# A change to a kernel

A Trainium2 kernel in Tile. Each change is traced through the code before it is run; then its result is given, and at the end why.

## The inputs

From the reference program:

~~~python
kernel_name = 'mk_seq_postln_d1_jaxref_r8_3449e5'
~~~

The reference program's inputs, by name, type and shape:

~~~text
L0_attn_x: float32 [2, 1024, 256]
L0_attn_Wq: float32 [256, 256]
L0_attn_Wk: float32 [256, 64]
L0_attn_Wv: float32 [256, 64]
L0_attn_Wo: float32 [256, 256]
L0_ffn_router_w: float32 [8, 256]
L0_ffn_gate_up_proj: float32 [8, 256, 1024]
L0_ffn_down_proj: float32 [8, 512, 256]
L0_ffn_shared_gate_w: float32 [256, 512]
L0_ffn_shared_up_w: float32 [256, 512]
L0_ffn_shared_down_w: float32 [512, 256]
~~~

## The kernel

This version passes the check below.

~~~python
from contextlib import ExitStack
import concourse.bass as bass
import concourse.tile as tile
from concourse import mybir
from concourse.bass import ts
from concourse.masks import make_identity
from concourse._compat import with_exitstack
F32 = mybir.dt.float32
AF = mybir.ActivationFunctionType
ALU = mybir.AluOpType
AX = mybir.AxisListType
PSUM = bass.MemoryType.PSUM
P = 128
N_HEAD = 16
N_KV = 4
REP = N_HEAD // N_KV
HD = 16
PAD = 32
EPS = 1e-5
LOWEST = -3.4e38
MASKED = -3.0e38
def alibi_slopes():
    start = 2.0 ** (-(2.0 ** (-(4 - 3))))
    return [start * start**i for i in range(N_KV)]
@with_exitstack
def attn_moe_postln_kernel(
    ctx: ExitStack,
    tc: tile.TileContext,
    x: bass.AP,
    Wq: bass.AP,
    Wk: bass.AP,
    Wv: bass.AP,
    Wo: bass.AP,
    router_w: bass.AP,
    gate_up: bass.AP,
    down: bass.AP,
    sh_gate: bass.AP,
    sh_up: bass.AP,
    sh_down: bass.AP,
    out: bass.AP,
):
    nc = tc.nc
    B, T, C = x.shape
    E, _, F2 = gate_up.shape
    FF = F2 // 2
    KC = C // P
    FC = FF // P
    QT = T // P
    NTT = B * QT
    TB = 512
    TPB = TB // P
    scale = 1.0 / HD**0.5
    x_t = x.flatten_outer_dims().rearrange("(n p) c -> p n c", p=P)
    out_t = out.flatten_outer_dims().rearrange("(n p) c -> p n c", p=P)
    const = ctx.enter_context(tc.tile_pool(name="const", bufs=1))
    wpool = ctx.enter_context(tc.tile_pool(name="experts", bufs=2))
    stat = ctx.enter_context(tc.tile_pool(name="stat", bufs=4))
    xs = const.tile([P, NTT, C], F32, tag="xs", name="xs")
    wq_raw = const.tile([P, KC, C], F32, tag="wq_raw", name="wq_raw")
    wk_raw = const.tile([P, KC, N_KV * HD], F32, tag="wk_raw", name="wk_raw")
    wv_sb = const.tile([P, KC, N_KV * HD], F32, tag="wv", name="wv_sb")
    wo_pad = const.tile([P, REP, C], F32, tag="wo_pad", name="wo_pad")
    rw_raw = const.tile([E, C], F32, tag="rw_raw", name="rw_raw")
    nc.sync.dma_start(out=xs[:, 0:4, :], in_=x_t[:, 0:4, :])
    nc.scalar.dma_start(out=wk_raw, in_=Wk.rearrange("(c p) n -> p c n", p=P))
    nc.scalar.dma_start(out=wv_sb, in_=Wv.rearrange("(c p) n -> p c n", p=P))
    nc.scalar.dma_start(out=wq_raw, in_=Wq.rearrange("(c p) n -> p c n", p=P))
    for i in range(4, NTT, 4):
        nc.sync.dma_start(out=xs[:, i : i + 4, :], in_=x_t[:, i : i + 4, :])
    nc.gpsimd.memset(wo_pad, 0.0)
    for g in range(N_KV):
        nc.sync.dma_start(
            out=wo_pad[g * PAD : g * PAD + HD, :, :],
            in_=Wo[g * REP * HD : (g + 1) * REP * HD, :].rearrange("(r d) n -> d r n", d=HD),
        )
    nc.sync.dma_start(out=rw_raw, in_=router_w)
    def load_expert(e):
        wgu = wpool.tile([P, KC, F2], F32, tag="wgu", name=f"wgu_{e}")
        wd = wpool.tile([P, FC, C], F32, tag="wd", name=f"wd_{e}")
        if e < 0:
            nc.sync.dma_start(out=wgu[:, :, :FF], in_=sh_gate.rearrange("(c p) f -> p c f", p=P))
            nc.sync.dma_start(out=wgu[:, :, FF:], in_=sh_up.rearrange("(c p) f -> p c f", p=P))
            nc.sync.dma_start(out=wd, in_=sh_down.rearrange("(c p) n -> p c n", p=P))
        else:
            nc.sync.dma_start(out=wgu, in_=gate_up[e].rearrange("(c p) f -> p c f", p=P))
            nc.sync.dma_start(out=wd, in_=down[e].rearrange("(c p) n -> p c n", p=P))
        return wgu, wd
    weights = {e: load_expert(e) for e in (-1, 0)}
    ident = const.tile([P, P], F32, tag="ident", name="ident")
    make_identity(nc, ident)
    neg_half = const.tile([P, 1], F32, tag="neg_half", name="neg_half")
    nc.gpsimd.memset(neg_half, -0.5)
    wq_pad = const.tile([P, KC, N_HEAD, PAD], F32, tag="wq_pad", name="wq_pad")
    wk_pad = const.tile([P, KC, N_KV, REP, PAD], F32, tag="wk_pad", name="wk_pad")
    nc.gpsimd.memset(wk_pad, 0.0)
    nc.gpsimd.memset(wq_pad, 0.0)
    for c in range(KC):
        nc.vector.tensor_copy(
            wk_pad[:, c, :, :, 0:HD],
            wk_raw[:, c, :]
            .rearrange("p (g d) -> p g d", d=HD)
            .unsqueeze(2)
            .broadcast_to([P, N_KV, REP, HD]),
        )
        nc.vector.tensor_copy(
            wq_pad[:, c, :, 0:HD], wq_raw[:, c, :].rearrange("p (h d) -> p h d", d=HD)
        )
    bias = const.tile([P, N_KV, T], F32, tag="bias", name="bias")
    for g, slope in enumerate(alibi_slopes()):
        nc.gpsimd.iota(
            bias[:, g, :],
            [[1, T]],
            base=-(T - P),
            channel_multiplier=-1,
            allow_small_or_imprecise_dtypes=True,
        )
        nc.vector.tensor_scalar_mul(bias[:, g, :], bias[:, g, :], slope)
        nc.gpsimd.affine_select(
            out=bias[:, g, :],
            in_=bias[:, g, :],
            pattern=[[-1, T]],
            compare_op=ALU.is_ge,
            fill=MASKED,
            base=T - P,
            channel_multiplier=1,
        )
    sel = const.tile([E, E, P], F32, tag="sel", name="sel")
    nc.gpsimd.memset(sel, 1.0)
    nc.gpsimd.affine_select(
        out=sel,
        in_=sel,
        pattern=[[-1, E], [0, P]],
        compare_op=ALU.is_equal,
        fill=0.0,
        base=0,
        channel_multiplier=1,
    )
    iota_e = const.tile([P, E], F32, tag="iota_e", name="iota_e")
    nc.gpsimd.iota(
        iota_e, [[1, E]], base=0, channel_multiplier=0, allow_small_or_imprecise_dtypes=True
    )
    x1T = const.tile([P, KC, NTT * P], F32, tag="x1T", name="x1T")
    rwT = const.tile([P, KC, E], F32, tag="rwT", name="rwT")
    logits = const.tile([P, NTT, E], F32, tag="logits", name="logits")
    scT = const.tile([E, NTT * P], F32, tag="scT", name="scT")
    def layernorm(t):
        st = stat.tile([P, nc.vector.BN_STATS_DIM], F32, tag="bn", name="bn")
        mv = stat.tile([P, nc.vector.BN_AGGR_DIM], F32, tag="mv", name="mv")
        rstd = stat.tile([P, 1], F32, tag="rstd", name="rstd")
        nc.vector.bn_stats(st, t)
        nc.vector.bn_aggr(mv, st)
        nc.vector.tensor_scalar_add(rstd, mv[:, 1:2], EPS)
        nc.gpsimd.tensor_tensor(rstd, rstd, neg_half, ALU.pow)
        nc.vector.tensor_scalar(t, t, mv[:, 0:1], rstd, ALU.subtract, ALU.mult)
    with (
        tc.tile_pool(name="xT", bufs=1) as xTp,
        tc.tile_pool(name="qk", bufs=1) as qkp,
        tc.tile_pool(name="vp", bufs=2) as vp,
        tc.tile_pool(name="prob", bufs=2) as pp,
        tc.tile_pool(name="probT", bufs=4) as ptp,
        tc.tile_pool(name="y", bufs=2) as yp,
        tc.tile_pool(name="ps_s", bufs=2, space=PSUM) as ps_s,
        tc.tile_pool(name="ps_t", bufs=2, space=PSUM) as ps_t,
        tc.tile_pool(name="ps_y", bufs=1, space=PSUM) as ps_y,
        tc.tile_pool(name="ps_m", bufs=1, space=PSUM) as ps_m,
    ):
        rps = ps_m.tile([P, KC, E], F32, tag="m", name="rps")
        for c in range(KC):
            nc.tensor.transpose(rps[:, c, :], rw_raw[:, ts(c, P)], ident[:E, :E])
        nc.vector.tensor_copy(rwT, rps)
        for b in range(B):
            xT = xTp.tile([P, KC, T], F32, tag="xT", name=f"xT_{b}")
            for c in range(KC):
                for i in range(0, QT, 4):
                    tp = ps_t.tile([P, 4, P], F32, tag="t", name="xtp")
                    for j in range(4):
                        nc.tensor.transpose(tp[:, j, :], xs[:, b * QT + i + j, ts(c, P)], ident)
                    nc.any.tensor_copy(
                        out=xT[:, c, i * P : (i + 4) * P], in_=tp.rearrange("p a b -> p (a b)")
                    )
            qT, kT = [], []
            for g in range(N_KV):
                kTg = qkp.tile([P, T], F32, tag=f"kT{g}", name=f"kT{g}_{b}")
                qTg = qkp.tile([P, T], F32, tag=f"qT{g}", name=f"qT{g}_{b}")
                for i in range(0, T, 512):
                    for dst, w, s in (
                        (kTg, wk_pad[:, :, g].rearrange("p c r d -> p c (r d)"), None),
                        (
                            qTg,
                            wq_pad[:, :, g * REP : (g + 1) * REP].rearrange("p c r d -> p c (r d)"),
                            scale,
                        ),
                    ):
                        pj = ps_t.tile([P, 512], F32, tag="t", name="pj")
                        for c in range(KC):
                            nc.tensor.matmul(
                                pj,
                                lhsT=w[:, c, :],
                                rhs=xT[:, c, i : i + 512],
                                start=(c == 0),
                                stop=(c == KC - 1),
                            )
                        if s is None:
                            nc.vector.tensor_copy(dst[:, i : i + 512], pj)
                        else:
                            nc.scalar.activation(dst[:, i : i + 512], pj, AF.Copy, scale=s)
                qT.append(qTg)
                kT.append(kTg)
            v = vp.tile([P, QT, N_KV, PAD], F32, tag="v", name=f"v_{b}")
            nc.gpsimd.memset(v, 0.0)
            for i in range(QT):
                pv = ps_t.tile([P, N_KV, HD], F32, tag="t", name="pv")
                for c in range(KC):
                    nc.tensor.matmul(
                        pv.rearrange("p g d -> p (g d)"),
                        lhsT=xT[:, c, ts(i, P)],
                        rhs=wv_sb[:, c, :],
                        start=(c == 0),
                        stop=(c == KC - 1),
                    )
                nc.vector.tensor_copy(v[:, i, :, 0:HD], pv)
            for qt in range(QT):
                W = (qt + 1) * P
                tt = b * QT + qt
                sums = stat.tile([P, REP, N_KV], F32, tag="sums", name="sums")
                yT = ps_y.tile([P, REP, P], F32, tag="y", name="yT")
                for g in range(N_KV):
                    prob = pp.tile([P, REP, T], F32, tag="prob", name="prob")
                    mx = stat.tile([P, REP], F32, tag="mx", name="mx")
                    for r in range(REP):
                        rows = slice(r * PAD, (r + 1) * PAD)
                        s_ps = ps_s.tile([P, T], F32, tag="s", name="s_ps")
                        for k0 in range(0, W, 512):
                            k1 = min(W, k0 + 512)
                            nc.tensor.matmul(
                                s_ps[:, k0:k1],
                                lhsT=qT[g][rows, ts(qt, P)],
                                rhs=kT[g][rows, k0:k1],
                                start=True,
                                stop=True,
                            )
                        nc.vector.tensor_tensor_reduce(
                            out=prob[:, r, :W],
                            in0=s_ps[:, :W],
                            in1=bias[:, g, T - W : T],
                            scale=1.0,
                            scalar=LOWEST,
                            op0=ALU.add,
                            op1=ALU.max,
                            accum_out=mx[:, r : r + 1],
                        )
                    nmx = stat.tile([P, REP], F32, tag="nmx", name="nmx")
                    nc.vector.tensor_scalar_mul(nmx, mx, -1.0)
                    for r in range(REP):
                        nc.scalar.activation(
                            prob[:, r, :W],
                            prob[:, r, :W],
                            AF.Exp,
                            bias=nmx[:, r : r + 1],
                            accum_out=sums[:, r, g : g + 1],
                        )
                    for kt in range(qt + 1):
                        tp = ps_t.tile([P, REP, P], F32, tag="t", name="ptp")
                        for r in range(REP):
                            nc.tensor.transpose(tp[:, r, :], prob[:, r, ts(kt, P)], ident)
                        pT = ptp.tile([P, REP, P], F32, tag="pT", name="pT")
                        if kt % 2 == 0:
                            nc.scalar.copy(pT, tp)
                        else:
                            nc.vector.tensor_copy(pT, tp)
                        nc.tensor.matmul(
                            yT[g * PAD : (g + 1) * PAD].rearrange("p r q -> p (r q)"),
                            lhsT=v[:, kt, g, :],
                            rhs=pT.rearrange("p r q -> p (r q)"),
                            start=(kt == 0),
                            stop=(kt == qt),
                        )
                rs = stat.tile([P, REP, N_KV], F32, tag="rs", name="rs")
                nc.vector.reciprocal(rs, sums)
                rb = yp.tile([P, REP, N_KV, PAD], F32, tag="rb", name="rb")
                nc.vector.tensor_copy(rb, rs.unsqueeze(3).broadcast_to([P, REP, N_KV, PAD]))
                r_ps = ps_m.tile([P, REP, P], F32, tag="m", name="r_ps")
                for r in range(REP):
                    nc.tensor.matmul(
                        r_ps[:, r, :],
                        lhsT=rb[:, r].rearrange("p g d -> p (g d)"),
                        rhs=ident,
                        start=True,
                        stop=True,
                    )
                r_sb = yp.tile([P, REP, P], F32, tag="r_sb", name="r_sb")
                nc.scalar.copy(r_sb, r_ps)
                y_sb = yp.tile([P, REP, P], F32, tag="y_sb", name="y_sb")
                nc.vector.tensor_mul(y_sb, yT, r_sb)
                o_ps = ps_m.tile([P, C], F32, tag="m", name="o_ps")
                for r in range(REP):
                    nc.tensor.matmul(
                        o_ps,
                        lhsT=y_sb[:, r, :],
                        rhs=wo_pad[:, r, :],
                        start=(r == 0),
                        stop=(r == REP - 1),
                    )
                nc.vector.tensor_add(xs[:, tt, :], xs[:, tt, :], o_ps)
                layernorm(xs[:, tt, :])
                tp = ps_m.tile([P, KC, P], F32, tag="m", name="x1tp")
                for c in range(KC):
                    nc.tensor.transpose(tp[:, c, :], xs[:, tt, ts(c, P)], ident)
                nc.scalar.copy(x1T[:, :, ts(tt, P)], tp)
                lg = ps_m.tile([P, E], F32, tag="m", name="lg")
                for c in range(KC):
                    nc.tensor.matmul(
                        lg,
                        lhsT=x1T[:, c, ts(tt, P)],
                        rhs=rwT[:, c, :],
                        start=(c == 0),
                        stop=(c == KC - 1),
                    )
                nc.vector.tensor_copy(logits[:, tt, :], lg)
            lgb = logits[:, b * QT : (b + 1) * QT, :]
            full = [P, QT, E]
            top = stat.tile([P, QT], F32, tag="top", name="top")
            nc.vector.tensor_reduce(top, lgb, AX.X, ALU.max)
            cand = stat.tile(full, F32, tag="cand", name="cand")
            nc.vector.tensor_tensor(cand, lgb, top.unsqueeze(2).broadcast_to(full), ALU.is_equal)
            nc.vector.tensor_scalar_mul(cand, cand, -float(E))
            nc.vector.tensor_add(cand, cand, iota_e.unsqueeze(1).broadcast_to(full))
            first = stat.tile([P, QT], F32, tag="first", name="first")
            nc.vector.tensor_reduce(first, cand, AX.X, ALU.min)
            nc.vector.tensor_tensor(cand, cand, first.unsqueeze(2).broadcast_to(full), ALU.is_equal)
            sig = stat.tile([P, QT], F32, tag="sig", name="sig")
            nc.scalar.activation(sig, top, AF.Sigmoid)
            nc.vector.tensor_mul(cand, cand, sig.unsqueeze(2).broadcast_to(full))
            for i in range(0, QT, 4):
                tp = ps_m.tile([E, 4, P], F32, tag="m", name="sctp")
                for j in range(4):
                    nc.tensor.matmul(
                        tp[:, j, :], lhsT=cand[:, i + j, :], rhs=ident, start=True, stop=True
                    )
                t0 = (b * QT + i) * P
                nc.vector.tensor_copy(scT[:, t0 : t0 + 4 * P], tp.rearrange("e a b -> e (a b)"))
    with (
        tc.tile_pool(name="xr", bufs=2) as xrp,
        tc.tile_pool(name="h", bufs=2) as hp,
        tc.tile_pool(name="act", bufs=3) as actp,
        tc.tile_pool(name="ps_gu", bufs=2, space=PSUM) as ps_gu,
        tc.tile_pool(name="ps_b", bufs=1, space=PSUM) as ps_b,
        tc.tile_pool(name="ps_d", bufs=2, space=PSUM) as ps_d,
    ):
        for e in range(-1, E):
            if e not in weights:
                weights[e] = load_expert(e)
            wgu, wd = weights[e]
            for tb in range(NTT * P // TB):
                xin = x1T[:, :, ts(tb, TB)]
                if e >= 0:
                    sc_ps = ps_b.tile([P, TB], F32, tag="b", name="sc_ps")
                    nc.tensor.matmul(
                        sc_ps, lhsT=sel[:, e, :], rhs=scT[:, ts(tb, TB)], start=True, stop=True
                    )
                    xr = xrp.tile([P, KC, TB], F32, tag="xr", name="xr")
                    nc.vector.tensor_mul(
                        xr, xin, sc_ps.unsqueeze(1).broadcast_to([P, KC, TB])
                    )
                    xin = xr
                h = hp.tile([P, FC, TB], F32, tag="h", name="h")
                for f in range(FC):
                    gp = ps_gu.tile([P, TB], F32, tag="g", name="gp")
                    up = ps_gu.tile([P, TB], F32, tag="u", name="up")
                    for dst, off in ((gp, 0), (up, FF)):
                        for c in range(KC):
                            nc.tensor.matmul(
                                dst,
                                lhsT=wgu[:, c, off + f * P : off + (f + 1) * P],
                                rhs=xin[:, c, :],
                                start=(c == 0),
                                stop=(c == KC - 1),
                            )
                    sg = actp.tile([P, TB], F32, tag="sg", name="sg")
                    nc.scalar.activation(sg, gp, AF.Silu)
                    nc.vector.tensor_mul(h[:, f, :], sg, up)
                for i in range(0, TPB, 2):
                    dp = ps_d.tile([P, 2, C], F32, tag="d", name="dp")
                    for j in range(2):
                        for f in range(FC):
                            nc.tensor.matmul(
                                dp[:, j, :],
                                lhsT=h[:, f, ts(i + j, P)],
                                rhs=wd[:, f, :],
                                start=(f == 0),
                                stop=(f == FC - 1),
                            )
                    t0 = tb * TPB + i
                    nc.vector.tensor_add(xs[:, t0 : t0 + 2, :], xs[:, t0 : t0 + 2, :], dp)
                    if e == E - 1:
                        for j in range(2):
                            layernorm(xs[:, t0 + j, :])
                        nc.sync.dma_start(
                            out=out_t[:, t0 : t0 + 2, :], in_=xs[:, t0 : t0 + 2, :]
                        )
_INS = [
    "L0_attn_x",
    "L0_attn_Wq",
    "L0_attn_Wk",
    "L0_attn_Wv",
    "L0_attn_Wo",
    "L0_ffn_router_w",
    "L0_ffn_gate_up_proj",
    "L0_ffn_down_proj",
    "L0_ffn_shared_gate_w",
    "L0_ffn_shared_up_w",
    "L0_ffn_shared_down_w",
]
_OUTS = [((2, 1024, 256), "float32")]
def kernel(**inputs):
    import numpy as _np
    import concourse.bacc as _bacc
    import concourse.tile as _tile
    from concourse import mybir as _mybir
    from concourse.bass_utils import run_bass_kernel_spmd as _run
    nc = _bacc.Bacc("TRN2", target_bir_lowering=False, num_devices=1)
    arrays, args = {}, []
    for name in _INS:
        a = _np.ascontiguousarray(inputs[name])
        arrays[f"in_{name}_dram"] = a
        args.append(
            nc.dram_tensor(
                f"in_{name}_dram", a.shape, _mybir.dt.from_np(a.dtype), kind="ExternalInput"
            ).ap()
        )
    for i, (shape, dtype) in enumerate(_OUTS):
        dt = _mybir.dt.from_np(_np.dtype(dtype))
        args.append(nc.dram_tensor(f"out_{i}_dram", shape, dt, kind="ExternalOutput").ap())
    with _tile.TileContext(nc) as tc:
        attn_moe_postln_kernel(tc, *args)
    r = _run(nc, [arrays], core_ids=[0])
    got = tuple(r.results[0][f"out_{i}_dram"] for i in range(len(_OUTS)))
    return got[0]
~~~

## The check

Each version is built for the chip and then run in the instruction-level simulator with its race detector on. The run must end, and the outputs must be finite and agree with the reference within bounds. A version can fail by a data race, a semaphore race, a deadlock, NaN or inf, wrong values, a read of memory that it has not written, or a refusal by the build. The simulator fills memory that was never written with NaN and refuses most reads of bytes that still belong to an earlier tile. Tile gives a tile its slot at its first write; tiles of one tag take their slots in the order in which the code first writes them, while other ready work may be reordered; a deadlock over slots is found when the kernel is built. The race detector takes semaphore waits and drains, with what follows from them, as order. Queue order serves between TensorE's matmuls and transposes, except in the row-tile case below; on another engine it does not order a compute instruction's write after an earlier compute instruction's read, whatever the distance. It also counts as data races, when nothing orders them, two engines on one PSUM bank and 32-partition quadrant, reads included; two matmuls from different row tiles of one tiling mode into one bank and quadrant; and two Pool instructions in which different Q7 cores both read or both write the same 16 partitions, the cores being counted from each operand's start partition. A wait on an engine's compute instruction covers its earlier compute instructions. Most reads of SBUF or PSUM bytes last written under another tensor's name are refused, padding included.

## Change 1, to the kernel above

~~~diff
--- before.py
+++ after.py
@@ -16,8 +16,10 @@
 REP = N_HEAD // N_KV
 HD = 16
 PAD = 32
+ROW_POS = 0
+ROW_MAX = 1
+ROW_HEAD = 16
 EPS = 1e-5
-LOWEST = -3.4e38
 MASKED = -3.0e38
 def alibi_slopes():
     start = 2.0 ** (-(2.0 ** (-(4 - 3))))
@@ -49,6 +51,7 @@
     NTT = B * QT
     TB = 512
     TPB = TB // P
+    HALF = N_KV // 2
     scale = 1.0 / HD**0.5
     x_t = x.flatten_outer_dims().rearrange("(n p) c -> p n c", p=P)
     out_t = out.flatten_outer_dims().rearrange("(n p) c -> p n c", p=P)
@@ -59,20 +62,15 @@
     wq_raw = const.tile([P, KC, C], F32, tag="wq_raw", name="wq_raw")
     wk_raw = const.tile([P, KC, N_KV * HD], F32, tag="wk_raw", name="wk_raw")
     wv_sb = const.tile([P, KC, N_KV * HD], F32, tag="wv", name="wv_sb")
-    wo_pad = const.tile([P, REP, C], F32, tag="wo_pad", name="wo_pad")
+    wo_sb = const.tile([P, KC, C], F32, tag="wo", name="wo_sb")
     rw_raw = const.tile([E, C], F32, tag="rw_raw", name="rw_raw")
     nc.sync.dma_start(out=xs[:, 0:4, :], in_=x_t[:, 0:4, :])
     nc.scalar.dma_start(out=wk_raw, in_=Wk.rearrange("(c p) n -> p c n", p=P))
+    nc.scalar.dma_start(out=wq_raw, in_=Wq.rearrange("(c p) n -> p c n", p=P))
     nc.scalar.dma_start(out=wv_sb, in_=Wv.rearrange("(c p) n -> p c n", p=P))
-    nc.scalar.dma_start(out=wq_raw, in_=Wq.rearrange("(c p) n -> p c n", p=P))
     for i in range(4, NTT, 4):
         nc.sync.dma_start(out=xs[:, i : i + 4, :], in_=x_t[:, i : i + 4, :])
-    nc.gpsimd.memset(wo_pad, 0.0)
-    for g in range(N_KV):
-        nc.sync.dma_start(
-            out=wo_pad[g * PAD : g * PAD + HD, :, :],
-            in_=Wo[g * REP * HD : (g + 1) * REP * HD, :].rearrange("(r d) n -> d r n", d=HD),
-        )
+    nc.sync.dma_start(out=wo_sb, in_=Wo.rearrange("(c p) n -> p c n", p=P))
     nc.sync.dma_start(out=rw_raw, in_=router_w)
     def load_expert(e):
         wgu = wpool.tile([P, KC, F2], F32, tag="wgu", name=f"wgu_{e}")
@@ -90,40 +88,49 @@
     make_identity(nc, ident)
     neg_half = const.tile([P, 1], F32, tag="neg_half", name="neg_half")
     nc.gpsimd.memset(neg_half, -0.5)
-    wq_pad = const.tile([P, KC, N_HEAD, PAD], F32, tag="wq_pad", name="wq_pad")
-    wk_pad = const.tile([P, KC, N_KV, REP, PAD], F32, tag="wk_pad", name="wk_pad")
-    nc.gpsimd.memset(wk_pad, 0.0)
-    nc.gpsimd.memset(wq_pad, 0.0)
+    wq_pad = const.tile([P, KC, REP, N_KV, PAD], F32, tag="wq_pad", name="wq_pad")
+    wk_pad = const.tile([P, KC, N_KV, PAD], F32, tag="wk_pad", name="wk_pad")
+    nc.vector.memset(wk_pad, 0.0)
+    nc.vector.memset(wq_pad, 0.0)
     for c in range(KC):
         nc.vector.tensor_copy(
-            wk_pad[:, c, :, :, 0:HD],
-            wk_raw[:, c, :]
-            .rearrange("p (g d) -> p g d", d=HD)
-            .unsqueeze(2)
-            .broadcast_to([P, N_KV, REP, HD]),
+            wk_pad[:, c, :, ROW_HEAD : ROW_HEAD + HD],
+            wk_raw[:, c, :].rearrange("p (g d) -> p g d", d=HD),
         )
-        nc.vector.tensor_copy(
-            wq_pad[:, c, :, 0:HD], wq_raw[:, c, :].rearrange("p (h d) -> p h d", d=HD)
+        for g in range(N_KV):
+            nc.vector.tensor_scalar_mul(
+                wq_pad[:, c, :, g, ROW_HEAD : ROW_HEAD + HD],
+                wq_raw[:, c, g * REP * HD : (g + 1) * REP * HD].rearrange(
+                    "p (r d) -> p r d", d=HD
+                ),
+                scale,
+            )
+    rowsel = const.tile([P, 2], F32, tag="rowsel", name="rowsel")
+    qbias = const.tile([P, 1], F32, tag="qbias", name="qbias")
+    slopes = const.tile([P, N_KV], F32, tag="slopes", name="slopes")
+    nc.vector.tensor_reduce(rowsel[:, 0:1], ident[:, ROW_POS::PAD], AX.X, ALU.add)
+    nc.vector.tensor_reduce(rowsel[:, 1:2], ident[:, ROW_MAX::PAD], AX.X, ALU.add)
+    for g, slope in enumerate(alibi_slopes()):
+        nc.vector.tensor_scalar_mul(
+            slopes[:, g : g + 1], ident[:, g * PAD + ROW_POS : g * PAD + ROW_POS + 1], slope
         )
-    bias = const.tile([P, N_KV, T], F32, tag="bias", name="bias")
-    for g, slope in enumerate(alibi_slopes()):
-        nc.gpsimd.iota(
-            bias[:, g, :],
-            [[1, T]],
-            base=-(T - P),
-            channel_multiplier=-1,
-            allow_small_or_imprecise_dtypes=True,
-        )
-        nc.vector.tensor_scalar_mul(bias[:, g, :], bias[:, g, :], slope)
-        nc.gpsimd.affine_select(
-            out=bias[:, g, :],
-            in_=bias[:, g, :],
-            pattern=[[-1, T]],
-            compare_op=ALU.is_ge,
-            fill=MASKED,
-            base=T - P,
-            channel_multiplier=1,
-        )
+    nc.vector.tensor_reduce(qbias, slopes, AX.X, ALU.add)
+    kaug = const.tile([P, T], F32, tag="kaug", name="kaug")
+    nc.gpsimd.iota(
+        kaug, [[1, T]], base=0, channel_multiplier=0, allow_small_or_imprecise_dtypes=True
+    )
+    nc.vector.tensor_scalar(kaug, kaug, rowsel[:, 0:1], rowsel[:, 1:2], ALU.mult, ALU.add)
+    mnegs = []
+    for i in range(2):
+        m = const.tile([P, REP, N_KV, PAD], F32, tag=f"mneg{i}", name=f"mneg{i}")
+        nc.gpsimd.memset(m, 0.0)
+        mnegs.append(m)
+    vs = []
+    for b in range(B):
+        v = const.tile([P, QT, N_KV, PAD], F32, tag=f"v{b}", name=f"v_{b}")
+        nc.gpsimd.memset(v, 0.0)
+        nc.gpsimd.memset(v[:, :, :, HD : HD + 1], 1.0)
+        vs.append(v)
     sel = const.tile([E, E, P], F32, tag="sel", name="sel")
     nc.gpsimd.memset(sel, 1.0)
     nc.gpsimd.affine_select(
@@ -154,169 +161,311 @@
         nc.vector.tensor_scalar(t, t, mv[:, 0:1], rstd, ALU.subtract, ALU.mult)
     with (
         tc.tile_pool(name="xT", bufs=1) as xTp,
-        tc.tile_pool(name="qk", bufs=1) as qkp,
-        tc.tile_pool(name="vp", bufs=2) as vp,
-        tc.tile_pool(name="prob", bufs=2) as pp,
-        tc.tile_pool(name="probT", bufs=4) as ptp,
+        tc.tile_pool(name="qk", bufs=2) as qkp,
+        tc.tile_pool(name="probT", bufs=3) as ptp,
+        tc.tile_pool(name="rowmax", bufs=2) as mp,
         tc.tile_pool(name="y", bufs=2) as yp,
-        tc.tile_pool(name="ps_s", bufs=2, space=PSUM) as ps_s,
-        tc.tile_pool(name="ps_t", bufs=2, space=PSUM) as ps_t,
+        tc.tile_pool(name="ps_st", bufs=3, space=PSUM) as ps_st,
         tc.tile_pool(name="ps_y", bufs=1, space=PSUM) as ps_y,
         tc.tile_pool(name="ps_m", bufs=1, space=PSUM) as ps_m,
+        tc.manual_schedule(engines={mybir.EngineType.PE}),
     ):
         rps = ps_m.tile([P, KC, E], F32, tag="m", name="rps")
         for c in range(KC):
             nc.tensor.transpose(rps[:, c, :], rw_raw[:, ts(c, P)], ident[:E, :E])
         nc.vector.tensor_copy(rwT, rps)
-        for b in range(B):
-            xT = xTp.tile([P, KC, T], F32, tag="xT", name=f"xT_{b}")
+        qT, kT, xT = {}, {}, {}
+        def do_xT(b, c, i):
+            if (c, i) == (0, 0):
+                xT[b] = xTp.tile([P, KC, T], F32, tag="xT", name=f"xT_{b}")
+            tp = ps_m.tile([P, 4, P], F32, tag="m", name="xtp")
+            for j in range(4):
+                nc.tensor.transpose(tp[:, j, :], xs[:, b * QT + i + j, ts(c, P)], ident)
+            nc.scalar.copy(xT[b][:, c, i * P : (i + 4) * P], tp.rearrange("p a b -> p (a b)"))
+        def project(b, w, i):
+            pj = ps_m.tile([P, 512], F32, tag="m", name="pj")
             for c in range(KC):
-                for i in range(0, QT, 4):
-                    tp = ps_t.tile([P, 4, P], F32, tag="t", name="xtp")
-                    for j in range(4):
-                        nc.tensor.transpose(tp[:, j, :], xs[:, b * QT + i + j, ts(c, P)], ident)
-                    nc.any.tensor_copy(
-                        out=xT[:, c, i * P : (i + 4) * P], in_=tp.rearrange("p a b -> p (a b)")
-                    )
-            qT, kT = [], []
-            for g in range(N_KV):
-                kTg = qkp.tile([P, T], F32, tag=f"kT{g}", name=f"kT{g}_{b}")
-                qTg = qkp.tile([P, T], F32, tag=f"qT{g}", name=f"qT{g}_{b}")
-                for i in range(0, T, 512):
-                    for dst, w, s in (
-                        (kTg, wk_pad[:, :, g].rearrange("p c r d -> p c (r d)"), None),
-                        (
-                            qTg,
-                            wq_pad[:, :, g * REP : (g + 1) * REP].rearrange("p c r d -> p c (r d)"),
-                            scale,
-                        ),
-                    ):
-                        pj = ps_t.tile([P, 512], F32, tag="t", name="pj")
-                        for c in range(KC):
-                            nc.tensor.matmul(
-                                pj,
-                                lhsT=w[:, c, :],
-                                rhs=xT[:, c, i : i + 512],
-                                start=(c == 0),
-                                stop=(c == KC - 1),
-                            )
-                        if s is None:
-                            nc.vector.tensor_copy(dst[:, i : i + 512], pj)
-                        else:
-                            nc.scalar.activation(dst[:, i : i + 512], pj, AF.Copy, scale=s)
-                qT.append(qTg)
-                kT.append(kTg)
-            v = vp.tile([P, QT, N_KV, PAD], F32, tag="v", name=f"v_{b}")
-            nc.gpsimd.memset(v, 0.0)
-            for i in range(QT):
-                pv = ps_t.tile([P, N_KV, HD], F32, tag="t", name="pv")
+                nc.tensor.matmul(
+                    pj,
+                    lhsT=w(c),
+                    rhs=xT[b][:, c, i : i + 512],
+                    start=(c == 0),
+                    stop=(c == KC - 1),
+                )
+            return pj
+        def do_k(b, i):
+            if i == 0:
+                kT[b] = qkp.tile([P, T], F32, tag="kT", name=f"kT_{b}")
+            pj = project(b, lambda c: wk_pad[:, c].rearrange("p g d -> p (g d)"), i)
+            nc.vector.tensor_add(kT[b][:, i : i + 512], pj, kaug[:, i : i + 512])
+        def do_q(b, r, i):
+            if (r, i) == (0, 0):
+                qT[b] = qkp.tile([P, REP, T], F32, tag="qT", name=f"qT_{b}")
+            pj = project(b, lambda c: wq_pad[:, c, r].rearrange("p g d -> p (g d)"), i)
+            nc.scalar.activation(qT[b][:, r, i : i + 512], pj, AF.Identity, bias=qbias)
+        def do_v(b, i):
+            pv = ps_m.tile([P, 4, N_KV, HD], F32, tag="m", name="pv")
+            for j in range(4):
                 for c in range(KC):
                     nc.tensor.matmul(
-                        pv.rearrange("p g d -> p (g d)"),
-                        lhsT=xT[:, c, ts(i, P)],
+                        pv[:, j].rearrange("p g d -> p (g d)"),
+                        lhsT=xT[b][:, c, ts(i + j, P)],
                         rhs=wv_sb[:, c, :],
                         start=(c == 0),
                         stop=(c == KC - 1),
                     )
-                nc.vector.tensor_copy(v[:, i, :, 0:HD], pv)
-            for qt in range(QT):
-                W = (qt + 1) * P
-                tt = b * QT + qt
-                sums = stat.tile([P, REP, N_KV], F32, tag="sums", name="sums")
-                yT = ps_y.tile([P, REP, P], F32, tag="y", name="yT")
-                for g in range(N_KV):
-                    prob = pp.tile([P, REP, T], F32, tag="prob", name="prob")
-                    mx = stat.tile([P, REP], F32, tag="mx", name="mx")
-                    for r in range(REP):
-                        rows = slice(r * PAD, (r + 1) * PAD)
-                        s_ps = ps_s.tile([P, T], F32, tag="s", name="s_ps")
-                        for k0 in range(0, W, 512):
-                            k1 = min(W, k0 + 512)
-                            nc.tensor.matmul(
-                                s_ps[:, k0:k1],
-                                lhsT=qT[g][rows, ts(qt, P)],
-                                rhs=kT[g][rows, k0:k1],
-                                start=True,
-                                stop=True,
-                            )
-                        nc.vector.tensor_tensor_reduce(
-                            out=prob[:, r, :W],
-                            in0=s_ps[:, :W],
-                            in1=bias[:, g, T - W : T],
-                            scale=1.0,
-                            scalar=LOWEST,
-                            op0=ALU.add,
-                            op1=ALU.max,
-                            accum_out=mx[:, r : r + 1],
-                        )
-                    nmx = stat.tile([P, REP], F32, tag="nmx", name="nmx")
-                    nc.vector.tensor_scalar_mul(nmx, mx, -1.0)
-                    for r in range(REP):
-                        nc.scalar.activation(
-                            prob[:, r, :W],
-                            prob[:, r, :W],
-                            AF.Exp,
-                            bias=nmx[:, r : r + 1],
-                            accum_out=sums[:, r, g : g + 1],
-                        )
-                    for kt in range(qt + 1):
-                        tp = ps_t.tile([P, REP, P], F32, tag="t", name="ptp")
-                        for r in range(REP):
-                            nc.tensor.transpose(tp[:, r, :], prob[:, r, ts(kt, P)], ident)
-                        pT = ptp.tile([P, REP, P], F32, tag="pT", name="pT")
-                        if kt % 2 == 0:
-                            nc.scalar.copy(pT, tp)
-                        else:
-                            nc.vector.tensor_copy(pT, tp)
-                        nc.tensor.matmul(
-                            yT[g * PAD : (g + 1) * PAD].rearrange("p r q -> p (r q)"),
-                            lhsT=v[:, kt, g, :],
-                            rhs=pT.rearrange("p r q -> p (r q)"),
-                            start=(kt == 0),
-                            stop=(kt == qt),
-                        )
-                rs = stat.tile([P, REP, N_KV], F32, tag="rs", name="rs")
-                nc.vector.reciprocal(rs, sums)
-                rb = yp.tile([P, REP, N_KV, PAD], F32, tag="rb", name="rb")
-                nc.vector.tensor_copy(rb, rs.unsqueeze(3).broadcast_to([P, REP, N_KV, PAD]))
-                r_ps = ps_m.tile([P, REP, P], F32, tag="m", name="r_ps")
+            nc.vector.tensor_copy(vs[b][:, i : i + 4, :, 0:HD], pv)
+        def projections(b):
+            for i in range(0, QT, 4):
+                for c in range(KC):
+                    yield lambda c=c, i=i: do_xT(b, c, i)
+            for i in range(0, T, 512):
+                yield lambda i=i: do_k(b, i)
                 for r in range(REP):
-                    nc.tensor.matmul(
-                        r_ps[:, r, :],
-                        lhsT=rb[:, r].rearrange("p g d -> p (g d)"),
-                        rhs=ident,
-                        start=True,
-                        stop=True,
-                    )
-                r_sb = yp.tile([P, REP, P], F32, tag="r_sb", name="r_sb")
-                nc.scalar.copy(r_sb, r_ps)
-                y_sb = yp.tile([P, REP, P], F32, tag="y_sb", name="y_sb")
-                nc.vector.tensor_mul(y_sb, yT, r_sb)
-                o_ps = ps_m.tile([P, C], F32, tag="m", name="o_ps")
-                for r in range(REP):
-                    nc.tensor.matmul(
-                        o_ps,
-                        lhsT=y_sb[:, r, :],
-                        rhs=wo_pad[:, r, :],
-                        start=(r == 0),
-                        stop=(r == REP - 1),
-                    )
-                nc.vector.tensor_add(xs[:, tt, :], xs[:, tt, :], o_ps)
-                layernorm(xs[:, tt, :])
-                tp = ps_m.tile([P, KC, P], F32, tag="m", name="x1tp")
-                for c in range(KC):
-                    nc.tensor.transpose(tp[:, c, :], xs[:, tt, ts(c, P)], ident)
-                nc.scalar.copy(x1T[:, :, ts(tt, P)], tp)
-                lg = ps_m.tile([P, E], F32, tag="m", name="lg")
-                for c in range(KC):
-                    nc.tensor.matmul(
-                        lg,
-                        lhsT=x1T[:, c, ts(tt, P)],
-                        rhs=rwT[:, c, :],
-                        start=(c == 0),
-                        stop=(c == KC - 1),
-                    )
-                nc.vector.tensor_copy(logits[:, tt, :], lg)
+                    yield lambda r=r, i=i: do_q(b, r, i)
+            for i in range(0, QT, 4):
+                yield lambda i=i: do_v(b, i)
+        rowmax = {}
+        def s_bursts(b, qt):
+            W = (qt + 1) * P
+            n = 1 if W <= 512 else 2
+            w = W // n
+            for r in range(REP):
+                for ch in range(n):
+                    for h in range(2):
+                        yield b, qt, r, ch, n, w, h
+        def start_s(burst):
+            b, qt, r, ch, n, w, h = burst
+            if (r, ch, h) == (0, 0, 0):
+                diag = mp.tile([P, REP, N_KV, P], F32, tag="diag", name="diag")
+                past = mp.tile([P, 2, REP, N_KV], F32, tag="past", name="past")
+                rowmax[b, qt] = diag, past
+            sp = ps_st.tile([P, HALF, 512], F32, tag="st", name="s_ps")
+            mms = [
+                lambda j=j: nc.tensor.matmul(
+                    sp[:, j, :w],
+                    lhsT=qT[b][(h * HALF + j) * PAD : (h * HALF + j + 1) * PAD, r, ts(qt, P)],
+                    rhs=kT[b][(h * HALF + j) * PAD : (h * HALF + j + 1) * PAD, ch * w : (ch + 1) * w],
+                    start=True,
+                    stop=True,
+                )
+                for j in range(HALF)
+            ]
+            return sp, mms
+        def end_s(burst, sp):
+            b, qt, r, ch, n, w, h = burst
+            diag, past = rowmax[b, qt]
+            gs = slice(h * HALF, (h + 1) * HALF)
+            before = w - P if ch == n - 1 else w
+            if before:
+                nc.vector.tensor_reduce(
+                    past[:, ch, r, gs], sp[:, :, :before], AX.X, ALU.max, negate=True
+                )
+            if ch == n - 1:
+                nc.scalar.copy(diag[:, r, gs, :], sp[:, :, before:w])
+        qS = {}
+        def row_maxima(b, qt):
+            diag, past = rowmax.pop((b, qt))
+            mneg = mnegs[qt % 2]
+            nc.gpsimd.affine_select(
+                out=diag,
+                in_=diag,
+                pattern=[[0, REP * N_KV], [-1, P]],
+                compare_op=ALU.is_ge,
+                fill=MASKED,
+                base=0,
+                channel_multiplier=1,
+            )
+            dm = stat.tile([P, REP, N_KV], F32, tag="dm", name="dm")
+            nc.vector.tensor_reduce(dm, diag, AX.X, ALU.max, negate=True)
+            parts = [past[:, ch] for ch in range(0 if qt == 0 else 1 if qt < 4 else 2)]
+            for p in parts[:-1]:
+                nc.vector.tensor_tensor(dm, dm, p, ALU.min)
+            if parts:
+                nc.vector.tensor_tensor(mneg[:, :, :, ROW_MAX], dm, parts[-1], ALU.min)
+            else:
+                nc.vector.tensor_copy(mneg[:, :, :, ROW_MAX], dm)
+            return mneg
+        def spread_maxima(b, qt, mneg):
+            mT = ps_m.tile([P, REP, P], F32, tag="m", name="mT")
+            for r in range(REP):
+                nc.tensor.transpose(mT[:, r, :], mneg[:, r].rearrange("p g d -> p (g d)"), ident)
+            q = mp.tile([P, REP, P], F32, tag="qS", name="qS")
+            nc.vector.tensor_add(q, qT[b][:, :, ts(qt, P)], mT)
+            qS[b, qt] = q
+        probs, yTs = {}, {}
+        def start_t(b, qt, kt, h):
+            tp = ps_st.tile([P, HALF, 512], F32, tag="st", name="t_ps")
+            mms = [
+                lambda j=j: nc.tensor.matmul(
+                    tp[:, j, :],
+                    lhsT=kT[b][(h * HALF + j) * PAD : (h * HALF + j + 1) * PAD, ts(kt, P)],
+                    rhs=qS[b, qt][
+                        (h * HALF + j) * PAD : (h * HALF + j + 1) * PAD
+                    ].rearrange("p r q -> p (r q)"),
+                    start=True,
+                    stop=True,
+                )
+                for j in range(HALF)
+            ]
+            return tp, mms
+        def end_t(b, qt, kt, h, tp):
+            if (b, qt, kt) not in probs:
+                probs[b, qt, kt] = ptp.tile([P, N_KV, 512], F32, tag="pT", name="pT")
+            p = probs[b, qt, kt][:, h * HALF : (h + 1) * HALF, :]
+            nc.scalar.activation(p, tp, AF.Exp)
+            if kt == qt:
+                nc.gpsimd.affine_select(
+                    out=p,
+                    in_=p,
+                    pattern=[[0, HALF * REP], [1, P]],
+                    compare_op=ALU.is_ge,
+                    fill=0.0,
+                    base=0,
+                    channel_multiplier=-1,
+                )
+        def product(b, qt, kt):
+            p = probs.pop((b, qt, kt))
+            if kt == 0:
+                yTs[b, qt] = ps_y.tile([P, 512], F32, tag="y", name="yT")
+            for g in range(N_KV):
+                nc.tensor.matmul(
+                    yTs[b, qt][g * PAD : (g + 1) * PAD],
+                    lhsT=vs[b][:, kt, g, :],
+                    rhs=p[:, g, :],
+                    start=(kt == 0),
+                    stop=(kt == qt),
+                )
+        def finish(b, qt):
+            tt = b * QT + qt
+            y_raw = yp.tile([P, REP, P], F32, tag="y_raw", name="y_raw")
+            y_n = yp.tile([P, N_KV, REP, HD], F32, tag="y_n", name="y_n")
+            y_nT = yp.tile([P, KC, P], F32, tag="y_nT", name="y_nT")
+            nc.scalar.copy(y_raw.rearrange("p r q -> p (r q)"), yTs.pop((b, qt)))
+            yield
+            yq = ps_m.tile([P, REP, N_KV, PAD], F32, tag="m", name="yq")
+            for r in range(REP):
+                nc.tensor.transpose(yq[:, r].rearrange("p g d -> p (g d)"), y_raw[:, r, :], ident)
+            rs = stat.tile([P, REP, N_KV], F32, tag="rs", name="rs")
+            nc.vector.reciprocal(rs, yq[:, :, :, HD])
+            nc.vector.tensor_mul(
+                y_n.rearrange("p g r d -> p r g d"),
+                yq[:, :, :, 0:HD],
+                rs.unsqueeze(3).broadcast_to([P, REP, N_KV, HD]),
+            )
+            yield
+            tp = ps_m.tile([P, KC, P], F32, tag="m", name="ytp")
+            for c in range(KC):
+                nc.tensor.transpose(
+                    tp[:, c, :], y_n.rearrange("p g r d -> p (g r d)")[:, ts(c, P)], ident
+                )
+            nc.scalar.copy(y_nT, tp)
+            yield
+            o_ps = ps_m.tile([P, C], F32, tag="m", name="o_ps")
+            for c in range(KC):
+                nc.tensor.matmul(
+                    o_ps, lhsT=y_nT[:, c, :], rhs=wo_sb[:, c, :], start=(c == 0), stop=(c == KC - 1)
+                )
+            nc.vector.tensor_add(xs[:, tt, :], xs[:, tt, :], o_ps)
+            layernorm(xs[:, tt, :])
+            yield
+            yield
+            tp = ps_m.tile([P, KC, P], F32, tag="m", name="x1tp")
+            for c in range(KC):
+                nc.tensor.transpose(tp[:, c, :], xs[:, tt, ts(c, P)], ident)
+            nc.scalar.copy(x1T[:, :, ts(tt, P)], tp)
+            yield
+            lg = ps_m.tile([P, E], F32, tag="m", name="lg")
+            for c in range(KC):
+                nc.tensor.matmul(
+                    lg,
+                    lhsT=x1T[:, c, ts(tt, P)],
+                    rhs=rwT[:, c, :],
+                    start=(c == 0),
+                    stop=(c == KC - 1),
+                )
+            nc.vector.tensor_copy(logits[:, tt, :], lg)
+        steps = [(b, qt, kt) for b in range(B) for qt in range(QT) for kt in range(qt + 1)]
+        first = {}
+        for n, (b, qt, kt) in enumerate(steps):
+            first.setdefault((b, qt), n)
+        queue, due = [], []
+        for b, qt in first:
+            for burst in s_bursts(b, qt):
+                queue.append(burst)
+                due.append(first[b, qt] - 4)
+        def run(bursts):
+            for starts in zip(*[m for _, m in bursts]):
+                for mm in starts:
+                    mm()
+        def alone():
+            burst = queue.pop(0)
+            due.pop(0)
+            sp, mms = start_s(burst)
+            for mm in mms:
+                mm()
+            end_s(burst, sp)
+        for piece in projections(0):
+            piece()
+        while due and due[0] <= 0:
+            alone()
+        fill = list(projections(1))
+        posts = []
+        maxima = {}
+        keys = list(first)
+        for n, (b, qt, kt) in enumerate(steps):
+            if n == 0:
+                spread_maxima(b, qt, row_maxima(b, qt))
+            nxt = keys[keys.index((b, qt)) + 1] if (b, qt) != keys[-1] else None
+            want = 0
+            for k, d in enumerate(due):
+                want = max(want, -(-(k + 1) // max(1, d - n + 1)))
+            for h in range(2):
+                pair = None
+                if want:
+                    burst = queue.pop(0)
+                    due.pop(0)
+                    want -= 1
+                    pair = burst, *start_s(burst)
+                th = 1 - pair[0][-1] if pair else h
+                if pair and h == 1:
+                    th = [x for x in range(2) if x != done][0]
+                done = th
+                tp, mms = start_t(b, qt, kt, th)
+                if pair:
+                    for mm in pair[2]:
+                        mm()
+                for mm in mms:
+                    mm()
+                if pair:
+                    end_s(pair[0], pair[1])
+                end_t(b, qt, kt, th, tp)
+            while want > 0:
+                alone()
+                want -= 1
+            if n:
+                pb, pq, pk = steps[n - 1]
+                product(pb, pq, pk)
+                if pk == pq:
+                    posts.append(finish(pb, pq))
+            for p in list(posts):
+                try:
+                    next(p)
+                except StopIteration:
+                    posts.remove(p)
+            if fill and b == 0 and n >= 4:
+                fill.pop(0)()
+            if nxt and n + 1 == first[nxt]:
+                spread_maxima(*nxt, row_maxima(*nxt))
+        product(*steps[-1])
+        posts.append(finish(B - 1, QT - 1))
+        while posts:
+            for p in list(posts):
+                try:
+                    next(p)
+                except StopIteration:
+                    posts.remove(p)
+        for b in range(B):
             lgb = logits[:, b * QT : (b + 1) * QT, :]
             full = [P, QT, E]
             top = stat.tile([P, QT], F32, tag="top", name="top")
@@ -325,9 +474,11 @@
             nc.vector.tensor_tensor(cand, lgb, top.unsqueeze(2).broadcast_to(full), ALU.is_equal)
             nc.vector.tensor_scalar_mul(cand, cand, -float(E))
             nc.vector.tensor_add(cand, cand, iota_e.unsqueeze(1).broadcast_to(full))
-            first = stat.tile([P, QT], F32, tag="first", name="first")
-            nc.vector.tensor_reduce(first, cand, AX.X, ALU.min)
-            nc.vector.tensor_tensor(cand, cand, first.unsqueeze(2).broadcast_to(full), ALU.is_equal)
+            first_e = stat.tile([P, QT], F32, tag="first", name="first")
+            nc.vector.tensor_reduce(first_e, cand, AX.X, ALU.min)
+            nc.vector.tensor_tensor(
+                cand, cand, first_e.unsqueeze(2).broadcast_to(full), ALU.is_equal
+            )
             sig = stat.tile([P, QT], F32, tag="sig", name="sig")
             nc.scalar.activation(sig, top, AF.Sigmoid)
             nc.vector.tensor_mul(cand, cand, sig.unsqueeze(2).broadcast_to(full))
~~~

### Trace

1. Hunks in order.
 - Constants: `ROW_POS`, `ROW_MAX`, `ROW_HEAD` and `HALF` arrive; `LOWEST` goes.
 - Loads: `wo_pad` becomes `wo_sb` [128,2,256].
 - Setup: `wq_pad` and `wk_pad` are relaid with head data at rows 16..31. `bias` is replaced by `rowsel`, `qbias`, `slopes` and `kaug`. `mneg0/1` and `v0/1` become const tiles.
 - Pools: `qk` 2, `probT` 3, `rowmax` 2 (tags `diag`, `past`, `qS`), `ps_st` 3, `ps_y` 1, `ps_m` 1, plus `manual_schedule` of PE.
 - Attention body: projections, score bursts S, row maxima, transposed scores T, `product`, the `finish` generator, and a step loop with a burst queue.
 - Router: `first` is renamed `first_e`.

2. PSUM space. `s_ps`/`t_ps` are [128,2,512] fp32, 4 KiB or two banks each; three slots take six. `yT` takes one and `m` one, eight in all. That fits exactly.

3. Row tiles. Do two row tiles meet in one bank? In `start_s` and `start_t`, index j gives a row tile and also its own 2 KiB bank. A paired T burst takes the other half. A slot returns only after its reader. `product` uses all 128 rows and one column quadrant per g. No shared bank and quadrant arises.

4. Arithmetic. `ident[:, ROW_POS::PAD]` sums to 1 on partitions 0, 32, 64, 96. `kaug` is therefore k on the position row and 1 on the maximum row; `qbias` puts the slope on the position row. The missing -slope·q is constant per query, so softmax drops it. The minimum of negated maxima gives -max. Column `HD` of `v` is 1, so `yq[:, :, :, HD]` is the sum of probabilities. `y_n` in (g r d) order matches Wo's rows. Values close.

5. First writes. For qt=0, w=128, `before`=0, so `past` is unwritten, and `parts` is empty. For qt=3, one chunk: `past[:,0]`. For qt=4, w=320: `before` is 320, then 192; both are read and written. Zeroed `mneg` and `v` supply padding. Closed.

6. Single-slot tags. Every `m` tile is written and consumed inside one call or between two yields. `yT` is copied by the first `next(p)` in the same step as its last `product`, ahead of the next key's first product. `pT` has at most two live tiles against three slots. None forms a cycle.

7. Queue against `fill`. Do batch 1 bursts start before `qT[1]` exists? `first` is 0,1,3,6,10,15,21,28, then 36,37,39,42,46,51,57,64; `due` is four less. The prologue pops qt 0..2 (24 bursts). Counting after those, cumulative ends are 8,24,40,56,72 for batch 0 (qt 3..7), then 80,88,96,104,120,136,152,168 for batch 1. At n=0, `want` = ceil(24/7) = 4. It stays 4 through n=3 (n=3: ceil(28/9)=4), so 16 are popped. From n=4 it is 3: n=4 gives 24/8=3; n=20 gives ceil(40/19)=3; n=30 gives ceil(42/18)=3. Popped after step n is 16+3(n-3). Batch 1 starts at index 72, in n=22. `fill` has 4+10+2=16 pieces, run in n=4..19. Closed; but bursts run ahead of the maxima.

8. Run-ahead against `diag` (two slots). Batch 1 qt1 starts at index 80, n=25, while qt7 of batch 0 and batch 1 qt0 hold both slots. Does that block? `diag` is released by `affine_select` and the `dm` reduction, on Pool and DVE, with no later PE work needed. Those engines are not named in `manual_schedule`, so this ready work may go first. It closes.

9. Run-ahead against `past` (two slots). The last reader is `nc.vector.tensor_tensor(mneg[:, :, :, ROW_MAX], dm, parts[-1], ALU.min)`, which writes `mnegs[qt % 2]`. That write must follow the transposes of the key two before, which read the same `mneg` in `spread_maxima`. These are PE instructions, at a fixed place. So `past` of key j is released only after PE has passed the end of step first[j-2]-1.

10. Batch 0 by that rule. qt4's bursts begin at index 8, n=2; they need qt2's `past`, hence qt0's transposes, at n=0. Fine. Batch 1 qt3 begins at index 96, n=30; it needs qt1's `past`, hence the transposes of batch 0 qt7, at the end of n=27. Fine.

11. Batch 1 qt4 begins at index 104. Popped after n=32 is 103; n=33 pops 103, 104, 105 (`want` = ceil(33/15) = 3). Its bursts write `past[:, 0, ...]`, `before`=320. The two `past` slots are held by batch 1 qt2 and qt3. qt2's release needs the write of `mneg0`, which follows the qt0 transposes of batch 1. Those are issued by `spread_maxima(*nxt, ...)` when n+1 == 36, at the end of n=35. qt3's release needs qt1's transposes, at the end of n=36. Neither slot is free at n=33.

12. Can PE reach the end of n=35? Bursts 104 and 105 each hold one `st` slot, since their only reader is the blocked `tensor_reduce` into `past`. At n=34, `want` is ceil(30/14)=3, so h=0 begins with burst 106 (ch=1, `before`=192, also a `past` write). It takes the third `st` slot and holds it. The T tile of n=34 then has no slot. Its matmuls precede the qt0 transposes in PE order, and PE order is held by `tc.manual_schedule(engines={mybir.EngineType.PE})`. The cycle is: T matmul waits for an `st` slot, that waits for a `past` slot, that waits for the `mneg0` write, that waits for PE transposes behind the T matmul.

13. Could reordering elsewhere break it? DVE and ACT can do nothing about a reader that needs a later PE instruction. The unwritten `past` of qt0 takes no slot under the first-write rule, and counting it would only tighten the shortage.

14. Remaining: the router rename is only a name; `x1T` and `logits` are written before batch 1's routing. The accepted shape of `pattern=[[0, REP * N_KV], [-1, P]]` against a 4-D operand is not decided by printed lines, and the Trainium skill does not say; it is a lesser doubt. The slot cycle follows on every schedule that keeps PE order. The forecast is that the build finds a deadlock.

Verdict before the run: it deadlocks (chance of passing: 6 in 100).

### Result

The version deadlocked.

~~~text
DeadlockException: Deadlock detected!
Tile wgu_1_3580 (needed by I-3582, InstDMACopy from kernel.py::83) is waiting for a slot of tag 'wgu' of pool 'experts' (bufs=2); all of that tag's slots are held by wgu_-1_79, wgu_0_84.
Tile wd_1_3581 (needed by I-3583, InstDMACopy from kernel.py::84) is waiting for a slot of tag 'wd' of pool 'experts' (bufs=2); all of that tag's slots are held by wd_-1_80, wd_0_85.
Tile past_1766 (needed by I-1773, InstTensorReduce from kernel.py::261) is waiting for a slot of tag 'past' (without tag= or offset=, a tile's tag is its name) of pool 'rowmax' (bufs=2); all of that tag's slots are held by past_1583, past_1673.
Tile t_ps_1788 (needed by I-1791, InstMatmult from kernel.py::300) is waiting for a slot of tag 'st' of pool 'ps_st' (bufs=3); all of that tag's slots are held by s_ps_1767, s_ps_1775, s_ps_1787.
If the tiles on a line above must be live at the same time, raise bufs= for their tag or give some of them another tag.
  line 585, in kernel: with _tile.TileContext(nc) as tc:
~~~

## Trying a fix

Steps 9, 11 and 12 found this fault. `past_1766` is batch 1's qt4 tile; `past_1583` and `past_1673` are qt2's and qt3's. `s_ps_1767`, `s_ps_1775` and `s_ps_1787` hold the `st` slots that `t_ps_1788` needs. Tag `past` needs three slots; pool `stat` gives four.

~~~diff
--- before.py
+++ after.py
@@ -239,5 +239,5 @@
             if (r, ch, h) == (0, 0, 0):
                 diag = mp.tile([P, REP, N_KV, P], F32, tag="diag", name="diag")
-                past = mp.tile([P, 2, REP, N_KV], F32, tag="past", name="past")
+                past = stat.tile([P, 2, REP, N_KV], F32, tag="past", name="past")
                 rowmax[b, qt] = diag, past
             sp = ps_st.tile([P, HALF, 512], F32, tag="st", name="s_ps")
~~~

At n=33 only qt2, qt3 and qt4 of batch 1 need `past`; qt1's went after n=27. Batch 1's qt5 starts at n=38, after qt3's release became possible, so four slots suffice. `dm` also has four, and `diag` drains without PE. Two more slots cost 256 bytes per partition. Hidden risks remain: exp above the diagonal may reach inf (0.707 * 127 is about 90) before `affine_select` clears it, and its pattern differs in shape from its operand. Chance of passing: 77 in 100.

The patched version produced NaN or inf.

~~~text
NonfiniteError: dt.float32@t_ps_403_set:[[1024, 128], [1, 1024]]_acted has 12 nonfinite elements, 0.0091552734375%
~~~

### A second try, on top of the first

The first try's fault is gone: the deadlock no longer shows, and an overflow it hid does. The message counts 12 nonfinite elements, 0.00916% of 128 * 1024, in the Exp of `t_ps_403`. `end_t` calls `nc.scalar.activation(p, tp, AF.Exp)` before `affine_select`. The query's maximum covers only k <= q, but a diagonal tile also holds k > q. Slope 2**-0.5 adds up to 0.707 * 127 = 89.8, before the change of score, while fp32 exp overflows above about 88.7. A few far corner elements therefore become inf, though the fill would zero them. Tiles with kt < qt hold only covered keys. The repair masks before Exp. Pool cannot read PSUM, so the diagonal tile is copied to `p`, filled with `MASKED`, then exponentiated. Only forbidden scores change.

~~~diff
--- before.py
+++ after.py
@@ -314,6 +314,6 @@
                 probs[b, qt, kt] = ptp.tile([P, N_KV, 512], F32, tag="pT", name="pT")
             p = probs[b, qt, kt][:, h * HALF : (h + 1) * HALF, :]
-            nc.scalar.activation(p, tp, AF.Exp)
             if kt == qt:
+                nc.vector.tensor_copy(p, tp)
                 nc.gpsimd.affine_select(
                     out=p,
@@ -321,8 +321,11 @@
                     pattern=[[0, HALF * REP], [1, P]],
                     compare_op=ALU.is_ge,
-                    fill=0.0,
+                    fill=MASKED,
                     base=0,
                     channel_multiplier=-1,
                 )
+                nc.scalar.activation(p, p, AF.Exp)
+            else:
+                nc.scalar.activation(p, tp, AF.Exp)
         def product(b, qt, kt):
             p = probs.pop((b, qt, kt))
~~~

Exp of -3.0e38 gives 0, as in the first kernel, and every permitted score minus its maximum is at most rounding above 0. No inf can arise in these tiles. The copy reads `tp` without needing later PE work, so the `st` slots still drain and no tile is added. What remains is the rest of the pipeline, which has not yet run to its end: a race or a wrong value beyond the first diagonal tiles could still show. Chance of passing: 84 in 100.

The patched version passed the check.

The run confirms both patches together: the deadlock and the nonfinite Exp are gone, and the outputs agree with the reference; the patched version was not run on a chip. They cure both faults. The second puts a Vector copy and the Pool fill before a diagonal tile's Exp, so Exp no longer starts straight from PSUM there. The run-ahead and the fixed PE order stay.

## Why change 1 failed

In Tile, a slot returns only after every access to its tile. The last reader of `past` also writes `mneg`, so it inherits `mneg`'s wait on PE transposes, whose place `manual_schedule` fixes. Before the change no such queue existed: each group's scores and maxima came just before its use, with PE free to be reordered.

The second rule is arithmetic: a row maximum bounds only the keys it was taken over. The first kernel added `bias`, which holds `MASKED`, before both the maximum and Exp. The change still kept forbidden keys out of the maximum, but sent their unmasked scores through Exp and cleared the results only afterwards.

On a chip. The build stops while the instructions are being ordered, so no program exists and nothing reaches a chip.

The trace in hindsight. Steps 9 to 12 decided the deadlock, and their burst counts hold on recounting: `want` is 4 for n=0 to 3 and 3 through n=34, so n=33 pops 103 to 105 and n=34 begins with 106. The result settles step 13's question: reordering on DVE or ACT does not break the cycle.

Step 4's "Values close" overlooked the range of Exp on the diagonal tiles, which the deadlock hid until the first try. Step 14's doubt about the 4-D `diag` operand of `affine_select` is settled by the patched version, which keeps that call and passes.

To carry over. When producers are moved ahead of their consumers under a fixed PE order, trace each tile's release through everything its last reader waits for, write-after-read dependencies included, and compare the run-ahead in keys with the slot count at every key's first burst. When a mask is moved, check that the values it used to hide stay within the range of every function they now pass through.
